# A change to a kernel

A Trainium2 kernel in raw Bass. Each change is traced through the code before it is run; then its result is given, and at the end why.

## The inputs

From the reference program:

~~~python
kernel_name = 'mk_decoder_preln_d1_seqx_r4_34af18'
~~~

The reference program's inputs, by name, type and shape:

~~~text
x: float32 [4, 512, 512]
ctx_1024: float32 [4, 512, 256]
L0_attn_Wq: float32 [512, 512]
L0_attn_bq: float32 [512]
L0_attn_Wk: float32 [512, 64]
L0_attn_bk: float32 [64]
L0_attn_Wv: float32 [512, 64]
L0_attn_bv: float32 [64]
L0_attn_Wo: float32 [512, 512]
L0_attn_bo: float32 [512]
L0_xattn_in_proj_w: float32 [512, 256]
L0_xattn_conv_w: float32 [512, 1, 4]
L0_xattn_conv_b: float32 [512]
L0_xattn_x_proj_w: float32 [48, 512]
L0_xattn_dt_proj_w: float32 [512, 16]
L0_xattn_dt_proj_b: float32 [512]
L0_xattn_A_log: float32 [512, 16]
L0_xattn_D: float32 [512]
L0_ffn_router_weight: float32 [16, 512]
L0_ffn_e_bias: float32 [16]
L0_ffn_w_up: float32 [16, 512, 256]
L0_ffn_w_down: float32 [16, 256, 512]
L0_ffn_shared_up: float32 [512, 1024]
L0_ffn_shared_down: float32 [1024, 512]
~~~

## The kernel

This version passes the check below. Parts that the changes do not touch are left out, as marked.

~~~python
import math
import concourse.bass as bass
from concourse import mybir
from contextlib import ExitStack
F32 = mybir.dt.float32
BF16 = mybir.dt.bfloat16
I32 = mybir.dt.int32
U32 = mybir.dt.uint32
ALU = mybir.AluOpType
ACT = mybir.ActivationFunctionType
AX = mybir.AxisListType
P = 128
B, T, D = 4, 512, 512
# ... lines 14 to 16 left out
NT = T // P
KD = D // P
# ... lines 19 to 21 left out
E, FE, FS = 16, 256, 1024
# ... lines 23 to 30 left out
def settle(eng, sem):
    eng.sem_inc(sem, 1)
class Track:
    def __init__(self, nc, ctx, name, names, credit=0):
        self.sem = ctx.enter_context(nc.semaphore(name))
        self.index = {n: k for k, n in enumerate(names)}
        self.n, self.credit, self.next = len(names), credit, 0
    def start(self, eng, made=0):
        if self.credit or made:
            eng.sem_inc(self.sem, self.credit * self.n + made)
    def done(self, instruction, name):
        assert self.index[name] == self.next % self.n, (name, self.next % self.n)
        self.next += 1
        instruction.then_inc(self.sem, 1)
    def wait(self, eng, it, name):
        eng.wait_ge(self.sem, (it + self.credit) * self.n + self.index[name] + 1)
class Signal:
    def __init__(self, nc, ctx, name, step=1):
        self.sem = ctx.enter_context(nc.semaphore(name))
        self.step, self.count = step, 0
    def tick(self, n):
        assert n == self.count, (n, self.count)
        self.count += 1
        return self.step
    def upto(self, n):
        return (n + 1) * self.step
def project(nc, d, keep):
    ctx = ExitStack()
    with ctx:
        def sb(name, shape, dt=F32):
            return ctx.enter_context(nc.sbuf_tensor(name, shape, dt))
# ... lines 62 to 70 left out
        ident, k_4 = keep["ident"], keep["k_4"]
# ... lines 72 to 96 left out
        bank = [ctx.enter_context(nc.psum_tensor(f"pa{i}", [P, 512], F32)) for i in range(8)]
        four = range(4)
        LAST = B - 1
# ... lines 100 to 116 left out
        s_x = [signal(f"x{b}", 16) for b in range(B)]
# ... lines 118 to 133 left out
        block = ctx.enter_context(nc.Block())
        @block.sync
        def _(sp):
            def load_x(b):
                sp.dma_start(x_rows(b), d["x"][b, :, :].rearrange("(t p) c -> p t c", p=P)).then_inc(s_x[b].sem, s_x[b].tick(0))
# ... lines 139 to 181 left out
        def _(pool):
            pool.memset(ident[:, :], 0.0).then_inc(s_const.sem, s_const.tick(0))
            pool.wait_ge(s_const.sem, s_const.upto(0))
            pool.affine_select(out=ident[:, :], in_=ident[:, :], compare_op=ALU.not_equal, fill=1.0, base=0,
                                            pattern=[[-1, P]], channel_multiplier=1).then_inc(s_const.sem, s_const.tick(1))
            pool.memset(keep["mask"][:, :], 0.0).then_inc(s_const.sem, s_const.tick(2))
            pool.wait_ge(s_const.sem, s_const.upto(2))
            pool.affine_select(out=keep["mask"][:, :], in_=keep["mask"][:, :], compare_op=ALU.is_ge, fill=MASKED,
                                            base=0, pattern=[[-1, P]], channel_multiplier=1).then_inc(s_const.sem, s_const.tick(3))
            pool.memset(xp[:, :, 0:TAPS - 1], 0.0).then_inc(s_const.sem, s_const.tick(4))
            pool.memset(eps[:, :], EPS).then_inc(s_const.sem, s_const.tick(5))
            pool.wait_ge(s_const.sem, s_const.upto(5))
            pool.tensor_copy(keep["ident_bf"][:, :], ident[:, :]).then_inc(s_const.sem, s_const.tick(6))
            groups = w_x4[:, :, :].rearrange("p k (h s c) -> p k h s c", h=2, s=2)
            def twice(first):
                return w_x[:, :, first:first + R].rearrange("p k (a c) -> p k a c", a=1).broadcast_to([P, KD, 2, R])
            pool.wait_ge(s_wx.sem, s_wx.upto(0))
            for n, (s, c, first) in enumerate(((0, 0, 0), (1, 0, 0), (0, R, R), (1, R, R + N))):
                pool.tensor_copy(groups[:, :, :, s, c:c + R], twice(first)).then_inc(pool_wx.sem, pool_wx.tick(n))
            def weigh(b):
                for j in four:
                    pool.wait_ge(dve_dt.sem, dve_dt.upto(4 * b + j))
                    if j == 0:
                        pool.wait_ge(pe_rows.sem, pe_rows.upto(b))
                    pool.wait_ge(pool_skip.sem, pool_skip.upto(4 * b + j))
                    pool.tensor_tensor(u(b, j), keep["dt"][b][:, j * T:(j + 1) * T], u(b, j), ALU.mult).then_inc(pool_du.sem, pool_du.tick(4 * b + j))
            pool.wait_ge(s_rest.sem, s_rest.upto(6))
            for b in range(B):
                if b > 0:
                    pool.wait_ge(dve_conv.sem, dve_conv.upto(CONV * (b + 1) - 1))
                    weigh(b - 1)
                    pool.wait_ge(pe_du.sem, pe_du.upto(4 * (b - 1) + 3))
                for j in four:
                    pool.wait_ge(act_silu.sem, act_silu.upto(4 * b + j))
                    pool.tensor_scalar(skipped(b, j), u(b, j), skip_d[:, j:j + 1], 0.0, ALU.mult, ALU.add).then_inc(pool_skip.sem, pool_skip.tick(4 * b + j))
        @block.tensor
        def _(pe):
# ... lines 219 to 325 left out
        def _(act):
# ... lines 327 to 338 left out
            def skip(b):
                for l in range(4 if b < LAST else 2):
                    act.wait_ge(pe_du.sem, pe_du.upto(4 * b + l))
                    act.activation(keep["acc"][:, b, l * D:(l + 1) * D], bank[l][:, :], ACT.Copy).then_inc(act_du.sem, act_du.tick(4 * b + l))
# ... lines 343 to 405 left out
        def _(dve):
            def moments(b):
                dve.wait_ge(s_x[b].sem, s_x[b].upto(0))
# ... lines 409 to 496 left out
            for l in (2, 3):
                dve.wait_ge(pe_du.sem, pe_du.upto(4 * LAST + l))
# ... lines 499 to 501 left out
def mix(nc, d, keep):
    ctx = ExitStack()
    with ctx:
        def sb(name, shape, dt=F32):
            return ctx.enter_context(nc.sbuf_tensor(name, shape, dt))
        def signal(name):
            return Signal(nc, ctx, "b_" + name)
        ident, ident_bf, mask, k_4, b_all = keep["ident"], keep["ident_bf"], keep["mask"], keep["k_4"], keep["b_all"]
# ... lines 510 to 520 left out
        def pb(name):
            return ctx.enter_context(nc.psum_tensor(name, [P, 512], F32))
# ... lines 523 to 543 left out
        turn = {}
# ... lines 545 to 554 left out
        block = ctx.enter_context(nc.Block())
        @block.sync
        def _(sp):
            def preload(n):
                if n == 0:
                    sp.wait_ge(pool_dbu.sem, pool_dbu.upto(3 * N * KD - 1))
                    sp.wait_ge(act_da.sem, act_da.upto(3 * N * KD - 1))
                    sp.dma_start(keep["bo"], d["bo"].rearrange("(a n) -> a n", a=1).broadcast_to([P, D])).then_inc(keep["s_bo"].sem, keep["s_bo"].tick(0))
                if n < KD:
                    sp.dma_start(keep["wo"][:, n, :], d["wo"][n * P:(n + 1) * P, :]).then_inc(keep["s_wo"].sem, keep["s_wo"].tick(n))
                elif n < KD + 8:
                    for q in (2 * (n - KD), 2 * (n - KD) + 1):
                        b, t = q // NT, q % NT
                        sp.dma_start(keep["x1"][b][:, t, :], d["x"][b, t * P:(t + 1) * P, :]).then_inc(keep["s_x"][b].sem, keep["s_x"][b].tick(t))
            for i in range(2, STEPS):
                sp.wait_ge(pool_dbu.sem, pool_dbu.upto(4 * (i - 2) + 3))
                sp.dma_start(b_all[i % 2][:, :], d["b_flat"][i:i + 1, :].broadcast_to([P, T])).then_inc(s_b_all[i % 2].sem, s_b_all[i % 2].tick(i // 2))
                if i >= STEPS - 14:
                    preload(i - (STEPS - 14))
        @block.gpsimd
        def _(pool):
            def last_batch(j):
                dt, du = [keep[n][B - 1][:, j * T:(j + 1) * T] for n in ("dt", "du")]
                pool.tensor_tensor(du, dt, du, ALU.mult).then_inc(pool_du.sem, pool_du.tick(j))
            def weigh(unit):
                i, k = unit // KD, unit % KD
                if unit == (B - 1) * N * KD:
                    pool.wait_ge(pool_du.sem, pool_du.upto(KD - 1))
                if k == 0:
                    pool.wait_ge(s_b_all[i % 2].sem, s_b_all[i % 2].upto(i // 2))
                if unit >= 4:
                    pool.wait_ge(dve_scan.sem, dve_scan.upto(unit - 4))
                pool.tensor_tensor(dbu[:, k, :], keep["du"][i // N][:, k * T:(k + 1) * T], b_all[i % 2][:, :], ALU.mult).then_inc(pool_dbu.sem, pool_dbu.tick(unit))
            def add(n):
                i, t = n // 2, 2 * (n % 2) + 1
                pool.wait_ge(act_cy.sem, act_cy.upto(n))
                if n >= 2:
                    pool.wait_ge(pool_acc.sem, pool_acc.upto(n - 2))
                acc = keep["acc"][:, i // N, t * D:(t + 1) * D]
                pool.tensor_tensor(acc, acc, cy[n % 2][:, :], ALU.add).then_inc(pool_acc.sem, pool_acc.tick(n))
            def with_bias(t):
                if t == 0:
                    pool.wait_ge(keep["s_bo"].sem, keep["s_bo"].upto(0))
                    pool.wait_ge(keep["s_x"][0].sem, keep["s_x"][0].upto(NT - 1))
                pool.tensor_tensor(x1[:, t, :], x1[:, t, :], keep["bo"], ALU.add).then_inc(pool_xb.sem, pool_xb.tick(t))
            weigh(0)
            weigh(1)
            for g in range(UNITS + 3):
                if g + 1 < UNITS:
                    weigh(2 * g + 2)
                if 0 <= g - 3 < UNITS:
                    add(g - 3)
                if g + 1 < UNITS:
                    weigh(2 * g + 3)
                if g < KD:
                    last_batch(g)
                if g == UNITS + 1:
                    with_bias(0)
                elif g == UNITS + 2:
                    for t in range(1, NT):
                        with_bias(t)
        @block.tensor
        def _(pe):
            def scores(unit):
# ... lines 619 to 626 left out
                for x in range(2):
                    r = (2 * half + x) * DH
                    last = pe.matmul(sc[:, x, 0:n], keep["attn"][r:r + DH, b, m * T + j * P:m * T + (j + 1) * P],
                                     k_4[r:r + DH, b, m // 2, 0:n], start=False, stop=True, skip_group_check=True)
                last.then_inc(pe_s.sem, pe_s.tick(unit))
            def turn_prob(unit, part):
# ... lines 633 to 635 left out
                if turn[unit, part] >= 1:
                    pe.wait_ge(act_turn.sem, act_turn.upto(turn[unit, part] - 1))
                for n, x in enumerate(heads_of(unit, part)):
                    for t in range(j + 1):
                        at = (n * (j + 1) + t) * P
                        last = pe.transpose(tb[:, at:at + P], prob[:, x, off[j] + t * P:off[j] + (t + 1) * P], ident[:, :])
                last.then_inc(pe_turn.sem, pe_turn.tick(turn[unit, part]))
# ... lines 643 to 654 left out
            def spread(quad):
                pe.wait_ge(dve_rinv.sem, dve_rinv.upto(quad))
                if turn["r", quad] >= 1:
                    pe.wait_ge(act_turn.sem, act_turn.upto(turn["r", quad] - 1))
                for j in range(NT):
                    for h in range(4):
                        last = pe.matmul(tb[h * DH:(h + 1) * DH, j * P:(j + 1) * P], rinv[:, h, j:j + 1].broadcast_to([P, DH]),
                                         ident[:, :], start=True, stop=True)
                last.then_inc(pe_turn.sem, pe_turn.tick(turn["r", quad]))
            def turn_state(n, which):
# ... lines 665 to 671 left out
                for k in range(KD):
                    last = pe.transpose(yb[which][:, k * P:(k + 1) * P], state[i % 2][:, k, t * P:(t + 1) * P], ident[:, :])
                last.then_inc(pe_y.sem, pe_y.tick(2 * n + which))
            def project_out(first, end):
                for n in range(first, end):
# ... lines 677 to 682 left out
                    last = pe.matmul(out_bank[t], keep["attn"][:, 0, k * T + t * P:k * T + (t + 1) * P], keep["wo"][:, k, :],
# ... lines 684 to 726 left out
        @block.scalar
        def _(act):
# ... lines 729 to 741 left out
            def turned(unit, part):
                n = (unit % NT + 1) * P
                first, heads = heads_of(unit, part)[0], len(heads_of(unit, part))
                act.wait_ge(pe_turn.sem, pe_turn.upto(turn[unit, part]))
                if part == 0 and unit >= 2:
                    act.wait_ge(pe_pv.sem, pe_pv.upto(unit - 2))
                act.activation(prob_t[unit % 2][:, first * n:(first + heads) * n], tb[:, 0:heads * n], ACT.Copy).then_inc(act_turn.sem, act_turn.tick(turn[unit, part]))
            def spread(quad):
                act.wait_ge(pe_turn.sem, pe_turn.upto(turn["r", quad]))
                if quad >= 1:
                    act.wait_ge(dve_out.sem, dve_out.upto(quad - 1))
                act.activation(r_all[:, :], tb[:, :], ACT.Copy).then_inc(act_turn.sem, act_turn.tick(turn["r", quad]))
# ... lines 754 to 781 left out
        @block.vector
        def _(dve):
# ... lines 784 to 794 left out
            def weigh_c(n):
# ... lines 796 to 799 left out
                acc = keep["acc"][:, i // N, t * D:(t + 1) * D]
                dve.scalar_tensor_tensor(acc, yb[0][:, :], keep["c_flat"][:, i * NT + t:i * NT + t + 1], acc, ALU.mult, ALU.add).then_inc(dve_acc.sem, dve_acc.tick(n))
            def normalize(quad):
                b, m = quad // NT, quad % NT
                dve.wait_ge(pe_pv.sem, pe_pv.upto(8 * quad + 7))
                dve.wait_ge(act_turn.sem, act_turn.upto(turn["r", quad]))
                dve.tensor_tensor(keep["attn"][:, b, m * T:(m + 1) * T], ob[:, :], r_all[:, :], ALU.mult).then_inc(dve_out.sem, dve_out.tick(quad))
# ... lines 807 to 831 left out
class Router:
    def __init__(self, nc, ctx, keep, r, room):
        self.keep, self.r = keep, r
# ... lines 835 to 861 left out
        self.base = sb("base", [P, TT + 1, E])
# ... lines 863 to 877 left out
        self.s_bias = ctx.enter_context(nc.semaphore("d_bias"))
        self.s_const = ctx.enter_context(nc.semaphore("d_const"))
        self.s_chain = ctx.enter_context(nc.semaphore("d_chain"))
        self.s_exp = ctx.enter_context(nc.semaphore("d_exp"))
        self.s_count = ctx.enter_context(nc.semaphore("d_count"))
        self.s_prefix = ctx.enter_context(nc.semaphore("d_prefix"))
        self.s_inverse = ctx.enter_context(nc.semaphore("d_inverse"))
        self.s_token = ctx.enter_context(nc.semaphore("d_token"))
        self.links = 0
    def constants(self, pool):
        pool.memset(self.before_bf[:, :], 1.0).then_inc(self.s_const, 1)
        pool.wait_ge(self.s_const, 1)
        pool.affine_select(out=self.before_bf[:, :], in_=self.before_bf[:, :], compare_op=ALU.is_ge, fill=0.0, base=-1,
# ... lines 891 to 893 left out
        pool.memset(self.base[:, 0, :], 0.0).then_inc(self.s_const, 1)
        for out, pattern, first, per_partition in (
# ... lines 896 to 898 left out
            pool.iota(out[:, :], pattern, base=first, channel_multiplier=per_partition,
# ... lines 900 to 979 left out
    def place(self, dve, psum_before, psum_all):
        r, TT = self.r, B * NT
        hot, scratch, tmp, tile_id = [h[:, :, :] for h in self.hot], self.scratch, self.tmp, self.tile_id
        row_start, base, n_tiles, tile_end, ones, slot_f = self.row_start, self.base, self.n_tiles, self.tile_end, self.ones, self.slot_f
# ... lines 984 to 993 left out
        for t in range(TT):
            tt(base[:, t + 1, :], total[:, t, :], base[:, t, :], ALU.add)
        count = base[:, TT, :]
# ... lines 997 to 1002 left out
        link(dve.tensor_scalar(r["expert_i"][:, :], tile_id[:, :], float(E - 1), None, ALU.min))
        tt(n_tiles[:, :], tile_end[:, :], n_tiles[:, :], ALU.subtract)
        link(dve.tensor_scalar(n_tiles[:, :], n_tiles[:, :], float(P), None, ALU.mult))
        tt(tmp[:, :, :], psum_before[:, 0:TT * E].rearrange("p (t e) -> p t e", e=E), base[:, 0:TT, :], ALU.add)
# ... lines 1007 to 1025 left out
    def tokens(self, dve, psum):
# ... lines 1027 to 1036 left out
        dve.tensor_tensor(self.r["pair_i"][:, :], pair, none, ALU.add).then_inc(self.r["s_routed"], 1)
def close(nc, d, keep, r):
    ctx = ExitStack()
    with ctx:
        def sb(name, shape, dt=F32):
            return ctx.enter_context(nc.sbuf_tensor(name, shape, dt))
        def signal(name, step=1):
            return Signal(nc, ctx, "c_" + name, step)
        ident, attn = keep["ident"], keep["attn"]
        FK = FS // P
        w_flat = r["w_all"][:, :, :].rearrange("p e c -> p (e c)")
        U = r["w_all"].shape[2]
        def place(e, n, inner):
            return w_flat[:, e * U:(e + n) * U].rearrange("p (k c) -> p k c", c=inner)
        wo = keep["wo"]
        s_up = place(2, 2, FS)
        s_down = place(4, 2, D)
        h_t = place(9, 2, T)
        r["h_last"] = [attn[:, 0, m * T:(m + 1) * T] for m in range(EARLY)] \
            + [attn[:, 3, (m + 2) * T:(m + 3) * T] for m in range(2)] + [r["late"][:, m * T:(m + 1) * T] for m in range(4)]
        r["s_down_last"] = [attn[:, 1, m * D:(m + 1) * D] for m in range(EARLY)] \
            + [attn[:, 2 + m // 4, m % 4 * D:(m % 4 + 1) * D] for m in range(FK - EARLY)]
        def hidden(b, m):
            return h_t[:, m, :] if b < LAST else r["h_last"][m]
# ... lines 1061 to 1064 left out
        z = [attn[:, b, :].rearrange("p (t c) -> p t c", c=D) for b in range(B)]
        bo = keep["bo"]
        logit_t = r["w_all"][:, 13, 0:T]
# ... lines 1068 to 1073 left out
        bank = [ctx.enter_context(nc.psum_tensor(f"pc{i}", [P, 512], F32)) for i in range(8)]
        router = Router(nc, ctx, keep, r, [r["w_all"][:, e, :] for e in (7, 13, 0, 1)])
        four, eight = range(4), range(FK)
        LAST = B - 1
        s_wo, s_bo, s_x = keep["s_wo"], keep["s_bo"], keep["s_x"]
        s_up_in = signal("s_up", 16)
        s_keep = signal("keep", 16)
# ... lines 1081 to 1083 left out
        pe_wo, pe_zt, pe_nt, pe_lg, pe_lt, pe_up, pe_down = [signal("pe_" + n) for n in ("wo", "zT", "nT", "lg", "lT", "up", "down")]
        act_sd1, act_silu, act_sd2, act_nt, act_relu = [signal("act_" + n) for n in ("sd1", "silu", "sd2", "nT", "relu")]
        dve_x1, dve_st1, dve_ag1, dve_rs1, dve_z, dve_g, dve_x2, dve_st2, dve_ag2, dve_rs2, dve_n, dve_lt, dve_lg, dve_base = [
            signal("dve_" + n) for n in ("x1", "st1", "ag1", "rs1", "z", "g", "x2", "st2", "ag2", "rs2", "n", "lT", "lg", "base")]
        pool_xb, pool_sq = signal("pool_xb"), signal("pool_sq")
        pe_late, act_first = signal("pe_late"), signal("act_first")
        def down_bank(b, t):
# ... lines 1091 to 1107 stand in the diff
            sp.dma_start(s_up[:, :, :], d["s_up"].rearrange("(k p) n -> p k n", p=P)).then_inc(s_up_in.sem, s_up_in.tick(0))
            sp.dma_start(s_down, d["s_down"].rearrange("(k p) n -> p k n", p=P)).then_inc(s_down_in[0].sem, s_down_in[0].tick(0))
            save(0)
            sp.wait_ge(pe_wo.sem, pe_wo.upto(4 * (LAST - 1) + 3))
            expert(12)
            sp.wait_ge(pool_xb.sem, pool_xb.upto(4 * (LAST - 1) + 3))
            expert(15)
            for b in range(1, B):
                save(b)
            sp.wait_ge(s_keep.sem, s_keep.upto(B - 1))
            sp.wait_ge(pe_nt.sem, pe_nt.upto(4 * LAST + 3))
            for m in eight:
                sp.dma_start(weights(LAST, m), d["s_down"][m * P:(m + 1) * P, :]).then_inc(s_down_in[1].sem, s_down_in[1].tick(m))
            sp.wait_ge(pe_up.sem, pe_up.upto(FK * 2 - 1))
            expert(6)
            expert(8)
            sp.wait_ge(pe_down.sem, pe_down.upto(4 * 2 - 1))
            expert(4)
            expert(5)
            sp.wait_ge(pe_up.sem, pe_up.upto(FK * 3 - 1))
            expert(11)
            sp.wait_ge(r["s_routed"], 1)
            for e in (0, 1, 7, 13):
                expert(e)
            sp.wait_ge(pe_up.sem, pe_up.upto(FK * B - 1))
            for e in (14, 2, 3):
# ... lines 1134 to 1141 stand in the diff
            pool.memset(w_r[:, :, :], 0.0).then_inc(s_const.sem, s_const.tick(1))
            pool.wait_ge(s_bo.sem, s_bo.upto(0))
            for b in range(1, B):
                pool.wait_ge(s_x[b].sem, s_x[b].upto(NT - 1))
                for t in four:
                    pool.tensor_tensor(x1[b][:, t, :], x1[b][:, t, :], bo, ALU.add).then_inc(pool_xb.sem, pool_xb.tick(4 * (b - 1) + t))
            router.constants(pool)
            def square(b):
                for m in eight:
                    pool.wait_ge(act_relu.sem, act_relu.upto(FK * b + m))
                    pool.tensor_tensor(hidden(b, m), hidden(b, m), hidden(b, m), ALU.mult).then_inc(pool_sq.sem, pool_sq.tick(FK * b + m))
            for b in range(LAST):
                square(b)
            pool.wait_ge(r["s_routed"], 1)
            pool.wait_ge(s_keep.sem, s_keep.upto(B - 1))
            for i in range(2):
# ... lines 1158 to 1163 stand in the diff
                for t in range(first, end):
                    if b > 1:
                        pe.wait_ge(dve_x1.sem, dve_x1.upto(4 * (b - 2) + t))
                    for k in four:
                        last = pe.matmul(bank[t][:, :], attn[:, b, k * T + t * P:k * T + (t + 1) * P], wo[:, k, :], start=(k == 0), stop=(k == 3))
                    last.then_inc(pe_wo.sem, pe_wo.tick(4 * (b - 1) + t))
            def turn_z(b, first):
                pe.wait_ge(act_silu.sem, act_silu.upto(4 * b + 3))
                for l in (first, first + 1):
                    if 4 * b + l >= 2:
                        pe.wait_ge(dve_g.sem, dve_g.upto(4 * b + l - 2))
                    for t in four:
                        last = pe.transpose(bank[4 + l % 2][:, t * P:(t + 1) * P], z[b][:, t, l * P:(l + 1) * P], ident[:, :])
                    last.then_inc(pe_zt.sem, pe_zt.tick(4 * b + l))
            def turn_n(b, first):
# ... lines 1179 to 1181 left out
                for k in (first, first + 1):
                    if 4 * b + k >= 2:
                        pe.wait_ge(act_nt.sem, act_nt.upto(4 * b + k - 2))
                    for t in four:
                        last = pe.transpose(bank[6 + k % 2][:, t * P:(t + 1) * P], z[b][:, t, k * P:(k + 1) * P], ident[:, :])
                    last.then_inc(pe_nt.sem, pe_nt.tick(4 * b + k))
# ... lines 1188 to 1192 left out
            def turn_logits(b):
                pe.wait_ge(dve_lt.sem, dve_lt.upto(b))
                settle(pe, s_settle_pe.sem)
                for t in four:
                    last = pe.transpose(bank[7][:, t * P:(t + 1) * P], logit_t[:, t * P:(t + 1) * P], ident[:, :])
                last.then_inc(pe_lt.sem, pe_lt.tick(b))
            def up(b, first, end):
                for m in range(first, end):
                    n = FK * b + m
                    if n >= 2:
                        pe.wait_ge(act_relu.sem, act_relu.upto(n - 2))
                    else:
                        pe.wait_ge(dve_x1.sem, dve_x1.upto(4 * (LAST - 1) + n))
# ... lines 1206 to 1208 left out
            def down(b, t):
                out = down_bank(b, t)
                if b == 0 and t >= 2:
                    pe.wait_ge(dve_base.sem, dve_base.upto(t - 2))
                elif b == 1:
                    pe.wait_ge(dve_base.sem, dve_base.upto(4 * b - 1))
                if b == 1 and t >= 2:
                    pe.wait_ge(dve_lg.sem, dve_lg.upto(LAST))
                for m in eight:
                    if t == 0:
                        pe.wait_ge(pool_sq.sem, pool_sq.upto(FK * b + m))
                    last = pe.matmul(out[:, :], hidden(b, m)[:, t * P:(t + 1) * P], weights(b, m), start=(m == 0), stop=(m == FK - 1))
                last.then_inc(pe_down.sem, pe_down.tick(4 * b + t))
            def down_by_part(b):
                pe.wait_ge(s_down_in[1].sem, s_down_in[1].upto(FK - 1))
                pe.wait_ge(dve_base.sem, dve_base.upto(4 * b - 1))
                for m in eight:
                    pe.wait_ge(pool_sq.sem, pool_sq.upto(FK * b + m))
                    for t in four:
                        last = pe.matmul(down_bank(b, t)[:, :], hidden(b, m)[:, t * P:(t + 1) * P], weights(b, m), start=(m == 0), stop=(m == FK - 1))
                        if m == FK - 1:
# ... lines 1230 to 1241 stand in the diff
                for t in four:
                    if t == NT - 1:
                        pe.wait_ge(act_first.sem, act_first.upto(0))
                    for m in range(EARLY):
                        last = pe.matmul(down_bank(b, t)[:, :], hidden(b, m)[:, t * P:(t + 1) * P], weights(b, m), start=(m == 0), stop=(m == EARLY - 1))
                    last.then_inc(pe_down.sem, pe_down.tick(4 * b + t))
# ... lines 1248 to 1261 left out
            up(0, 0, 2)
            turn_logits(0)
            turn_z(1, 0)
            up(0, 2, 3)
            turn_z(1, 2)
            up(0, 3, 5)
            turn_z(2, 0)
            up(0, 5, 6)
            turn_n(1, 0)
            turn_z(2, 2)
            up(0, 6, 7)
            turn_n(1, 2)
            up(0, 7, 8)
            logits(1)
            pe.wait_ge(s_down_in[0].sem, s_down_in[0].upto(0))
            pe.wait_ge(dve_x1.sem, dve_x1.upto(4 * (LAST - 1) + 3))
# ... lines 1278 to 1287 left out
            up(1, 0, 2)
            turn_logits(2)
            turn_n(3, 0)
            up(1, 2, 3)
            turn_n(3, 2)
            up(1, 3, 5)
            logits(3)
            up(1, 5, 8)
# ... lines 1296 to 1298 left out
            pe.wait_ge(dve_g.sem, dve_g.upto(4 * LAST + 3))
            router.count(pe, bank[4][:, 0:256], bank[4][:, 256:512])
            up(2, 0, 8)
            router.collect(pe, bank[5])
            up(3, 0, 8)
# ... lines 1304 to 1309 stand in the diff
            def first_deviation(b):
                act.wait_ge(dve_ag1.sem, dve_ag1.upto(4 * b + 3))
                act.activation(rstd[0][b % 2][:, :], mean_var[0][b % 2][:, :, 1], ACT.Sqrt, bias=eps[:, 0:1]).then_inc(act_sd1.sem, act_sd1.tick(b))
            def second_deviation(b):
# ... lines 1314 to 1319 left out
            def turned(b, first):
                act.wait_ge(dve_x2.sem, dve_x2.upto(4 * b + 3))
                for k in (first, first + 1):
                    act.wait_ge(pe_nt.sem, pe_nt.upto(4 * b + k))
                    act.activation(norm_t[b][:, k, :], bank[6 + k % 2][:, :], ACT.Copy).then_inc(act_nt.sem, act_nt.tick(4 * b + k))
            def relu(b, first, end):
                for m in range(first, end):
                    act.wait_ge(pe_up.sem, pe_up.upto(FK * b + m))
                    if 0 < b < LAST:
                        act.wait_ge(pe_down.sem, pe_down.upto(4 * b - 1))
                    act.activation(hidden(b, m), bank[m % 2][:, :], ACT.Relu).then_inc(act_relu.sem, act_relu.tick(FK * b + m))
# ... lines 1331 to 1358 left out
            act.wait_ge(dve_lg.sem, dve_lg.upto(LAST))
            router.exponent(act)
            relu(2, 0, 8)
            act.wait_ge(s_keep.sem, s_keep.upto(B - 1))
# ... lines 1363 to 1370 stand in the diff
                return keep["acc"][:, b, t * D:(t + 1) * D]
            def project_out(b, first, end):
                for t in range(first, end):
                    if b > 0:
# ... lines 1375 to 1422 left out
            def base(b, t):
                dve.wait_ge(pe_down.sem, pe_down.upto(4 * b + t))
                dve.tensor_tensor(acc(b, t), down_bank(b, t)[:, :], acc(b, t), ALU.add).then_inc(dve_base.sem, dve_base.tick(4 * b + t))
# ... lines 1426 to 1448 left out
            base(0, 0)
            gate(3)
            base(0, 1)
            normalize_n(3)
            base(0, 2)
            copy_logits(2)
            base(0, 3)
            add_logits(2)
            copy_logits(3)
            add_logits(3)
            router.choose(dve)
            for t in four:
                base(1, t)
# ... lines 1462 to 1470 stand in the diff
        def sb(name, shape, dt=F32):
            return ctx.enter_context(nc.sbuf_tensor(name, shape, dt))
        r = {
            "w_all": keep["w_all"],
            "weight": [sb(f"weight{k}", [P, B * NT])[:, :] for k in range(2)],
# ... lines 1476 to 1482 stand in the diff
            "s_x": [ctx.enter_context(nc.semaphore(f"e_x{s}")) for s in range(3)],
# ... lines 1484 to 1492 stand in the diff
    FK = FE // P
    TT = B * NT
# ... lines 1495 to 1505 stand in the diff
    s_o = ctx.enter_context(nc.semaphore("e_out"))
    pe_m = Track(nc, ctx, "e_pe_main", ["up0", "up1"], 2)
    pe_x = Track(nc, ctx, "e_pe_x", ["xT"], 2)
    pe_l = Track(nc, ctx, "e_pe_lag", ["down"], 2)
    act_x = Track(nc, ctx, "e_act_x", ["xT"], 2)
    act_l = Track(nc, ctx, "e_act_lag", ["y"], 2)
    dve_m = Track(nc, ctx, "e_dve_main", ["relu", "sq"], 2)
    dve_w = Track(nc, ctx, "e_dve_weights", ["up0", "up1"])
    pair = Track(nc, ctx, "e_pair", ["first", "second"], 2)
# ... lines 1515 to 1526 stand in the diff
            sp.dma_start(back[t], d["sorted_y"][2 * t * P:2 * (t + 1) * P, :].rearrange("(p k) c -> p (k c)", k=2)).then_inc(s_g[t], 16)
        with sp.Fori(0, B) as b:
            for t in range(NT):
# ... lines 1530 to 1537 stand in the diff
            pool.indirect_dma_start(out=x_in[i % XB], out_offset=None, in_=d["norm_rows"],
                                    in_offset=bass.IndirectOffsetOnAxis(ap=r["token_i"][:, i:i + 1], axis=0))\
                .then_inc(s_x[i % XB], 16)
        def store(i):
            act_l.wait(pool, i, "y")
            pool.indirect_dma_start(out=d["sorted_y"][0:2 * B * T, :], in_=y[i % 2], in_offset=None, bounds_check=2 * B * T - 1, oob_is_err=False,
                                    out_offset=bass.IndirectOffsetOnAxis(ap=r["pair_i"][:, i:i + 1], axis=0))\
                .then_inc(s_y[i % 2], 16)
        load(2)
        load(3)
        for i in range(SLOT_TILES):
# ... lines 1549 to 1561 stand in the diff
            if main:
                act_x.wait(pe, i, "xT")
                dve_m.wait(pe, i - 2, "relu")
                for f in range(FK):
                    dve_w.wait(pe, i, f"up{f}")
                    for k in range(KD):
# ... lines 1568 to 1583 stand in the diff
                    last = pe.matmul(bank[6 + s1][:, :], h_t[s1][:, f * P:(f + 1) * P], r["w_all"][:, e, KD * FE + f * D:KD * FE + (f + 1) * D],
                                     start=(f == 0), stop=(f == FK - 1))
                pe_l.done(last, "down")
        run(step)
        act_x.wait(pe, LAST, "xT")
        dve_m.wait(pe, LAST, "sq")
        for t in range(NT):
# ... lines 1591 to 1598 stand in the diff
            ahead, main, lag = parts
            s1 = 1 - s
            if ahead:
                pe_x.wait(act, i + 1, "xT")
                pe_m.wait(act, i - 1, "up1")
                act_x.done(act.activation(x_t[s1], bank[s1][:, :], ACT.Copy), "xT")
            if lag:
                pe_l.wait(act, i - 1, "down")
                if i >= 3:
# ... lines 1608 to 1635 stand in the diff
                dve_m.done(dve.tensor_scalar(h_t[s], bank[2 + s][:, 0:FE], 0.0, None, ALU.max), "relu")
                dve_m.wait(dve, i, "relu")
                dve_m.done(dve.tensor_tensor(h_t[s], h_t[s], h_t[s], ALU.mult), "sq")
        run(step)
        for t in range(TT):
            dve.wait_ge(s_g[t], 16)
            acc = keep["acc"][:, t // NT, (t % NT) * D:(t % NT + 1) * D]
            if t // NT == B - 1:
                dve.wait_ge(s_late_out.sem, s_late_out.upto(t % NT))
                dve.tensor_tensor(acc, bank[t % NT][:, :], acc, ALU.add).then_inc(s_late_add.sem, s_late_add.tick(t % NT))
                dve.wait_ge(s_late_add.sem, s_late_add.upto(t % NT))
            for k in range(2):
                if k == 1:
# ... lines 1649 to 1654 stand in the diff
            return ctx.enter_context(nc.sbuf_tensor(name, shape, dt))
        keep = {
            "ident": sb("ident", [P, P]),
            "ident_bf": sb("ident_bf", [P, P], BF16),
            "mask": sb("mask", [P, P], BF16),
            "logits": sb("logits", [P, B, NT * E]),
            "acc": sb("acc", [P, B, NT * D]),
            "attn": sb("attn", [P, B, NT * D]),
        }
        keep["w_all"] = sb("w_all", [P, E, SLOT])
        keep["arena"] = keep["w_all"][:, :, :].rearrange("p e c -> p (e c)")
        keep["wo"] = keep["w_all"][:, 12, :].rearrange("p (k c) -> p k c", c=D)
        keep["x1"] = [keep["w_all"][:, e, :].rearrange("p (t c) -> p t c", c=D) for e in (6, 8, 11, 14)]
        keep["bo"] = keep["w_all"][:, 15, 0:D]
        keep["s_wo"], keep["s_bo"] = [Signal(nc, ctx, n + "_in", 16) for n in ("wo", "bo")]
        keep["s_x"] = [Signal(nc, ctx, f"x_again{b}", 16) for b in range(B)]
        keep["s_settle"], keep["s_settle_pe"] = Signal(nc, ctx, "settle"), Signal(nc, ctx, "settle_pe")
        keep["s_late_out"], keep["s_late_add"] = Signal(nc, ctx, "late_out"), Signal(nc, ctx, "late_add")
        with ExitStack() as scan:
            def sb2(name, shape, dt=F32):
                return scan.enter_context(nc.sbuf_tensor(name, shape, dt))
            keep["dt"] = [keep["w_all"][:, e, :] for e in (6, 8, 11, 0)]
            keep["du"] = [keep["w_all"][:, e, :] for e in (12, 14, 15, 1)]
# ... lines 1678 to 1688 left out
def kernel(**inputs):
# ... lines 1690 to 1695 left out
    ins = {
# ... lines 1697 to 1704 left out
        "w_up": a["L0_ffn_w_up"], "w_down": a["L0_ffn_w_down"],
# ... lines 1706 to 1713 left out
    d["out"] = nc.dram_tensor("out_dram", (B, T, D), F32, kind="ExternalOutput").ap()
# ... lines 1715 to 1720 left out
    d["norms"] = nc.dram_tensor("norms", (B, T, D), F32, kind="Internal").ap()
    d["norm_rows"] = d["norms"].rearrange("b t c -> (b t) c")
    d["sorted_y"] = nc.dram_tensor("sorted_y", (SLOTS, D), F32, kind="Internal").ap()
# ... lines 1724 to 1727 left out
~~~

## The check

Each version is built for the chip and then run in the instruction-level simulator with its race detector on. The run must end, and the outputs must be finite and agree with the reference within bounds. A version can fail by a data race, a semaphore race, a deadlock, NaN or inf, wrong values, a read of memory that it has not written, or a refusal by the build. The simulator fills memory that was never written with NaN and refuses most reads of bytes that still belong to an earlier tile.

## Change 1, to the kernel above

~~~diff
--- before.py
+++ after.py
@@ -1091,17 +1091,22 @@
             if b == LAST:
                 return bank[(1, 4, 5, 0)[t]]
             return bank[2 + t % 2 + 4 * (t // 2)] if b > 0 else bank[2 + t % 2]
+        routed = tiles(nc, d, keep, ctx, r, bank, dve_base)
         block = ctx.enter_context(nc.Block())
         @block.sync
         def _(sp):
             def save(b):
                 sp.wait_ge(dve_n.sem, dve_n.upto(4 * b + 3))
                 sp.dma_start(d["norms"][b, :, :].rearrange("(t p) c -> p t c", p=P), z[b]).then_inc(s_keep.sem, s_keep.tick(b))
+            def expert_up(e):
+                sp.dma_start(r["w_all"][:, e, 0:KD * FE].rearrange("p (k n) -> p k n", k=KD),
+                             d["w_up"][e, :, :].rearrange("(k p) n -> p k n", p=P)).then_inc(r["s_w_up"], 16)
+            def expert_down(e):
+                sp.dma_start(r["w_all"][:, e, KD * FE:].rearrange("p (k n) -> p k n", k=FE // P),
+                             d["w_down"][e, :, :].rearrange("(k p) n -> p k n", p=P)).then_inc(r["s_w_down"], 16)
             def expert(e):
-                sp.dma_start(r["w_all"][:, e, 0:KD * FE].rearrange("p (k n) -> p k n", k=KD),
-                             d["w_up"][e, :, :].rearrange("(k p) n -> p k n", p=P)).then_inc(r["s_w"], 16)
-                sp.dma_start(r["w_all"][:, e, KD * FE:].rearrange("p (k n) -> p k n", k=FE // P),
-                             d["w_down"][e, :, :].rearrange("(k p) n -> p k n", p=P)).then_inc(r["s_w"], 16)
+                expert_up(e)
+                expert_down(e)
             sp.wait_ge(s_const.sem, s_const.upto(1))
             sp.dma_start(w_r[:, :, 0:E], d["w_r"].rearrange("(k p) n -> p k n", p=P)).then_inc(s_w_r.sem, s_w_r.tick(0))
             sp.dma_start(router.bias[:, :], d["e_bias"].rearrange("(a n) -> a n", a=1).broadcast_to([P, E])).then_inc(router.s_bias, 16)
@@ -1134,8 +1139,11 @@
                 expert(e)
             sp.wait_ge(pe_late.sem, pe_late.upto(0))
             expert(9)
+            sp.wait_ge(pe_late.sem, pe_late.upto(1))
+            expert_up(10)
             sp.wait_ge(pe_down.sem, pe_down.upto(4 * LAST - 1))
-            expert(10)
+            expert_down(10)
+            routed["sync"](sp)
         @block.gpsimd
         def _(pool):
             pool.memset(eps[:, :], EPS).then_inc(s_const.sem, s_const.tick(0))
@@ -1158,6 +1166,9 @@
                 pool.indirect_dma_start(out=r["x_first"][:, i, :], out_offset=None, in_=d["norm_rows"],
                                         in_offset=bass.IndirectOffsetOnAxis(ap=r["token_i"][:, i:i + 1], axis=0)).then_inc(r["s_x"][i], 16)
             square(LAST)
+            pool.wait_ge(pe_late.sem, pe_late.upto(2))
+            pool.wait_ge(pe_down.sem, pe_down.upto(4 * LAST + 3))
+            routed["gpsimd"](pool)
         @block.tensor
         def _(pe):
             def project_out(b, first, end):
@@ -1230,12 +1241,14 @@
                             last.then_inc(pe_down.sem, pe_down.tick(4 * b + t))
                     if m == FK // 2 - 1:
                         last.then_inc(pe_late.sem, pe_late.tick(0))
+                    if m == FK // 2 + 1:
+                        last.then_inc(pe_late.sem, pe_late.tick(1))
             def turn_first():
                 pe.wait_ge(act_relu.sem, act_relu.upto(FK * B - 1))
                 pe.wait_ge(r["s_x"][0], 16)
                 for k in four:
                     last = pe.transpose(bank[0][:, k * P:(k + 1) * P], r["x_first"][:, 0, k * P:(k + 1) * P], ident[:, :])
-                last.then_inc(pe_late.sem, pe_late.tick(1))
+                last.then_inc(pe_late.sem, pe_late.tick(2))
             def down_first_parts(b):
                 pe.wait_ge(r["s_routed"], 1)
                 pe.wait_ge(pool_sq.sem, pool_sq.upto(FK * b + EARLY - 1))
@@ -1304,6 +1317,7 @@
             down_by_part(2)
             turn_first()
             down_first_parts(3)
+            routed["tensor"](pe)
         @block.scalar
         def _(act):
             act.wait_ge(s_const.sem, s_const.upto(1))
@@ -1363,8 +1377,9 @@
             relu(3, 0, 4)
             act.wait_ge(r["s_routed"], 1)
             relu(3, 4, 8)
-            act.wait_ge(pe_late.sem, pe_late.upto(1))
+            act.wait_ge(pe_late.sem, pe_late.upto(2))
             act.activation(r["x_t"][0], bank[0][:, :], ACT.Copy).then_inc(act_first.sem, act_first.tick(0))
+            routed["scalar"](act)
         @block.vector
         def _(dve):
             def acc(b, t):
@@ -1462,9 +1477,15 @@
             router.place(dve, bank[4][:, 0:256], bank[4][:, 256:512])
             router.inverse(dve)
             router.tokens(dve, bank[5])
-            for b in range(2, B):
-                for t in four:
-                    base(b, t)
+            for t in four:
+                base(2, t)
+            dve.wait_ge(s_keep.sem, s_keep.upto(B - 1))
+            dve.wait_ge(pe_nt.sem, pe_nt.upto(4 * LAST + 3))
+            dve.wait_ge(r["s_routed"], 1)
+            routed["first_weights"](dve)
+            for t in four:
+                base(LAST, t)
+            routed["vector"](dve)
 def experts(nc, d, keep):
     ctx = ExitStack()
     with ctx:
@@ -1476,7 +1497,8 @@
             "expert_i": sb("expert_i", [P, SLOT_TILES], I32),
             "token_i": sb("token_i", [P, SLOT_TILES], U32),
             "pair_i": sb("pair_i", [P, SLOT_TILES], U32),
-            "s_w": ctx.enter_context(nc.semaphore("d_weights")),
+            "s_w_up": ctx.enter_context(nc.semaphore("d_weights_up")),
+            "s_w_down": ctx.enter_context(nc.semaphore("d_weights_down")),
             "s_routed": ctx.enter_context(nc.semaphore("d_routed")),
             "x_first": sb("x_first", [P, 2, D]),
             "late": sb("late", [P, LATE]),
@@ -1484,9 +1506,7 @@
         }
         r["x_t"] = [keep["attn"][:, 0, (2 + s) * D:(3 + s) * D] for s in range(2)]
         close(nc, d, keep, r)
-        with ExitStack() as inner:
-            tiles(nc, d, keep, inner, r)
-def tiles(nc, d, keep, ctx, r):
+def tiles(nc, d, keep, ctx, r, bank, dve_base):
     def sb(name, shape, dt=F32):
         return ctx.enter_context(nc.sbuf_tensor(name, shape, dt))
     ident = keep["ident"]
@@ -1495,11 +1515,10 @@
     x_in = [r["x_first"][:, 0, :], r["x_first"][:, 1, :], keep["attn"][:, 1, 0:D]]
     XB = len(x_in)
     x_t = r["x_t"]
-    w_up = [keep["attn"][:, 1, (1 + f) * D:(2 + f) * D].rearrange("p (k c) -> p k c", c=P) for f in range(FK)]
-    h_t = [keep["attn"][:, 1, 3 * D + s * FE:3 * D + (s + 1) * FE] for s in range(2)]
+    w_up = [keep["attn"][:, 1, (2 + f) * D:(3 + f) * D].rearrange("p (k c) -> p k c", c=P) for f in range(FK)]
+    h_t = [keep["attn"][:, 1, D + s * FE:D + (s + 1) * FE] for s in range(2)]
     y = [keep["attn"][:, 0, s * D:(s + 1) * D] for s in range(2)]
     back = [r["w_all"][:, t, 0:2 * D] for t in range(TT)]
-    bank = [ctx.enter_context(nc.psum_tensor(f"pe{i}", [P, 512], F32)) for i in range(8)]
     s_x = r["s_x"]
     s_y = [ctx.enter_context(nc.semaphore(f"e_y{s}")) for s in range(2)]
     s_g = [ctx.enter_context(nc.semaphore(f"e_g{s}")) for s in range(TT)]
@@ -1515,12 +1534,11 @@
     s_late_out, s_late_add = keep["s_late_out"], keep["s_late_add"]
     FK_S = FS // P
     LAST = SLOT_TILES - 1
-    block = ctx.enter_context(nc.Block())
+    BASES = 4 * (B - 1)
     def run(step):
         for i in range(SLOT_TILES + 1):
             step(i, i % 2, (i + 1 < SLOT_TILES, 0 <= i < SLOT_TILES, 0 < i))
-    @block.sync
-    def _(sp):
+    def sync(sp):
         sp.wait_ge(s_y[0], 16 * (LAST // 2 + 1))
         sp.wait_ge(s_y[1], 16 * (LAST // 2))
         for t in range(TT):
@@ -1530,8 +1548,7 @@
                 pair.wait(sp, b * NT + t, "second")
                 sp.dma_start(d["out"][b, t * P:(t + 1) * P, :], keep["acc"][:, b, t * D:(t + 1) * D]).then_inc(s_o, 16)
         sp.wait_ge(s_o, 16 * TT)
-    @block.gpsimd
-    def _(pool):
+    def gpsimd(pool):
         def load(i):
             if i >= XB:
                 pe_x.wait(pool, i - XB, "xT")
@@ -1549,13 +1566,20 @@
             if i + 4 < SLOT_TILES:
                 load(i + 4)
             store(i)
-    @block.tensor
-    def _(pe):
+    def tensor(pe):
         pe_m.start(pe)
         pe_x.start(pe, 1)
         pe_l.start(pe)
-        def expert(i):
-            return pe.value_load(r["expert_i"][0:1, i:i + 1], min_val=0, max_val=E - 1)
+        def turn(i):
+            s = i % 2
+            pe.wait_ge(s_x[i % XB], (i // XB) * 16 + 16)
+            act_x.wait(pe, i - 2, "xT")
+            if i <= 2:
+                pe.wait_ge(dve_base.sem, dve_base.upto(BASES + (0 if i == 1 else NT - 1)))
+            for k in range(KD):
+                last = pe.transpose(bank[s][:, k * P:(k + 1) * P], x_in[i % XB][:, k * P:(k + 1) * P], ident[:, :])
+            pe_x.done(last, "xT")
+        turn(1)
         def step(i, s, parts):
             ahead, main, lag = parts
             s1 = 1 - s
@@ -1568,16 +1592,12 @@
                         last = pe.matmul(bank[2 + s][:, f * P:(f + 1) * P], w_up[f][:, k, :], x_t[s][:, k * P:(k + 1) * P],
                                          start=(k == 0), stop=(k == KD - 1))
                     pe_m.done(last, f"up{f}")
-            if ahead:
-                pe.wait_ge(s_x[(i + 1) % XB], ((i + 1) // XB) * 16 + 16)
-                act_x.wait(pe, i - 1, "xT")
-                for k in range(KD):
-                    last = pe.transpose(bank[s1][:, k * P:(k + 1) * P], x_in[(i + 1) % XB][:, k * P:(k + 1) * P], ident[:, :])
-                pe_x.done(last, "xT")
+            if ahead and i > 0:
+                turn(i + 1)
             if lag:
                 if i == 1:
-                    pe.wait_ge(r["s_w"], 16 * 2 * E)
-                e = expert(i - 1)
+                    pe.wait_ge(r["s_w_down"], 16 * E)
+                e = expert_of(pe, i - 1)
                 dve_m.wait(pe, i - 1, "sq")
                 act_l.wait(pe, i - 3, "y")
                 for f in range(FK):
@@ -1591,8 +1611,7 @@
             for m in range(EARLY, FK_S):
                 last = pe.matmul(bank[t][:, :], r["h_last"][m][:, t * P:(t + 1) * P], r["s_down_last"][m], start=(m == EARLY), stop=(m == FK_S - 1))
             last.then_inc(s_late_out.sem, s_late_out.tick(t))
-    @block.scalar
-    def _(act):
+    def scalar(act):
         act_x.start(act, 1)
         act_l.start(act)
         def step(i, s, parts):
@@ -1608,28 +1627,28 @@
                     act.wait_ge(s_y[s1], (i - 1) // 2 * 16)
                 act_l.done(act.activation(y[s1], bank[6 + s1][:, :], ACT.Copy), "y")
         run(step)
-    @block.vector
-    def _(dve):
+    def expert_of(eng, i):
+        return eng.value_load(r["expert_i"][0:1, i:i + 1], min_val=0, max_val=E - 1)
+    def take(dve, e, i, f):
+        if i > 0:
+            pe_m.wait(dve, i - 1, f"up{f}")
+        up = r["w_all"][:, e, 0:KD * FE].rearrange("p (k c) -> p k c", c=FE)
+        dve_w.done(dve.tensor_copy(w_up[f], up[:, :, f * P:(f + 1) * P]), f"up{f}")
+    def first_weights(dve):
+        dve.wait_ge(r["s_w_up"], 16 * E)
+        e = expert_of(dve, 0)
+        for f in range(FK):
+            take(dve, e, 0, f)
+    def vector(dve):
         dve_m.start(dve)
         pair.start(dve)
-        def expert(i):
-            return dve.value_load(r["expert_i"][0:1, i:i + 1], min_val=0, max_val=E - 1)
-        def take(e, i, f):
-            if i > 0:
-                pe_m.wait(dve, i - 1, f"up{f}")
-            up = r["w_all"][:, e, 0:KD * FE].rearrange("p (k c) -> p k c", c=FE)
-            dve_w.done(dve.tensor_copy(w_up[f], up[:, :, f * P:(f + 1) * P]), f"up{f}")
-        dve.wait_ge(r["s_w"], 16 * 2 * E)
-        e = expert(0)
-        for f in range(FK):
-            take(e, 0, f)
         def step(i, s, parts):
             ahead, main, lag = parts
             s1 = 1 - s
             if ahead:
-                e = expert(i + 1)
+                e = expert_of(dve, i + 1)
                 for f in range(FK):
-                    take(e, i + 1, f)
+                    take(dve, e, i + 1, f)
             if main:
                 pe_m.wait(dve, i, "up1")
                 pe_l.wait(dve, i - 2, "down")
@@ -1649,6 +1668,7 @@
                     pair.wait(dve, t, "first")
                 pair.done(dve.scalar_tensor_tensor(acc, back[t][:, k * D:(k + 1) * D], r["weight"][k][:, t:t + 1], acc, ALU.mult, ALU.add),
                           ("first", "second")[k])
+    return {"sync": sync, "gpsimd": gpsimd, "tensor": tensor, "scalar": scalar, "vector": vector, "first_weights": first_weights}
 def decoder_layer(nc, d):
     with ExitStack() as ctx:
         def sb(name, shape, dt=F32):
~~~

### Trace

1. The hunks, in order.
- `tiles(...)` is now called inside `close`, before the block. `expert` splits into up and down halves with semaphores `s_w_up` and `s_w_down`.
- Sync: `expert_up(10)` follows `pe_late.upto(1)`, `expert_down(10)` follows `pe_down.upto(11)`, then `routed["sync"]`.
- Pool: two waits before `routed["gpsimd"]`.
- PE: `pe_late` tick 1 at m=5; `turn_first` becomes tick 2; `routed["tensor"]`.
- ACT: wait index 2; `routed["scalar"]`.
- DVE: `base(2,*)`, three waits, `first_weights`, `base(3,*)`, `routed["vector"]`.
- `w_up` moves to attn[1] 2D:4D and `h_t` to attn[1] D:2D. The `pe{i}` banks are dropped for `bank`.
- The second block and its barrier go. `turn(i)` replaces the ahead transposes, and `turn(1)` precedes step 0.

2. Sizes. `h_last` needs FK=8 entries: EARLY+2+4, so EARLY=2. `s_down_last[0:2]` is attn[1] 0:2D, and the rest is attn[2] and attn[3] 0:2D. A slot is U = KD*FE + 2*D = 1024+1024 = 2048 floats.

3. Does `expert_up(10)` overwrite hidden rows still in use? `place(9, 2, T)` gives m=0..3 in slot 9 and m=4..7 in slot 10. The up half is floats 0:1024 of slot 10, that is m=4,5. The increment `if m == FK // 2 + 1` sits on the last matmul of m=5, t=3, and PE matmuls complete in order. `hidden(3, m)` lies elsewhere. The down half is m=6,7 and waits for `pe_down` 12, which is raised at m=7. Both halves are covered. No matmul gets two increments, since `pe_down` ticks only at m=7.

4. `pe_late` ticks 0, 1, 2 are in trace order: m=3, m=5, `turn_first`. ACT waits for 3, which is the transpose into bank 0. The old sync wait `upto(0)` still means m=3, covering slot 9.

5. Weight counts. Experts issued: 12, 15, 6, 8, 4, 5, 11, 0, 1, 7, 13, 14, 2, 3, 9, 10, which is 16. Each semaphore reaches 256 = 16*E, and both waits ask for the full total, so partial DMA increments cannot satisfy them early. PE waits for `s_w_down` at i==1 before its first down read, and DVE waits for `s_w_up` before `take`. No printed line still uses `s_w`.

6. Could `first_weights` overwrite live data at attn[1] 2D:4D? The old contents are z[1]. Its readers are `save(1)`, closed by `s_keep.upto(3)` = 64, and `turn_n(1)`, closed by `pe_nt.upto(15)`. `turn_z(1)` came earlier on PE. The part of `s_down_last` in attn[1] stops at 2D, so PE's `down_first_parts(3)` reads 0:2D while DVE writes above it. With the old placement (D:3D) the overlap would have been real; the move removes it.

7. `h_t` at D:2D overlays `s_down_last[1]`. Its first write is the relu of step 0 on DVE, after `base(3,3)` waited for `pe_down` 16. All reads by `down_by_part(2)` and `down_first_parts(3)` are finished.

8. `x_in[2]` is attn[1] 0:D, or `s_down_last[0]`. `load(2)` follows the Pool wait `pe_down.upto(4 * LAST + 3)`. `load(3)` writes `x_first[0]`: its `pe_x.wait(0)` asks for 3, which `pe_x.start(pe, 1)` gives by a plain sequencer increment that by itself proves nothing about `turn_first`, though PE had waited for `act_first` before it. The added `pe_late.upto(2)` proves it. It also puts the second raise of `s_x[0]` after PE's wait for 16.

9. ACT has the same weakness: `act_x.start(act, 1)` raises 3 possibly before the `x_t[0]` copy finishes, and PE step 0 asks for 3. PE has already waited for `act_first.upto(0)` before t=3 of `down_first_parts`, and that increment is on the activation itself. The read of `x_t[0]` is ordered. `x_t[1]` lies in attn[0] 3D:4D, former z[0], and ACT waited for `s_keep` full.

10. PSUM without the barrier. `down_bank(3, t)` is 1, 4, 5, 0; for b=2 it is 2, 3, 6, 7.
- `turn(1)` writes bank 1 after `dve_base.upto(12)` = 13, so `base(3,0)` has read bank 1, and all of `base(2,*)` have read 2, 3, 6, 7.
- Step 0 writes bank 2, step 1 bank 3, and the lag of step 1 bank 6: all after that wait.
- `turn(2)` writes bank 0 after `dve_base` 16, which is `base(3,3)`.
- Banks 4 and 5 have no writer in the routed part. Late output into 0..3 follows `act_x` and `dve_m` for the last tile.

No bank is shared at once.

11. Track counts. `pe_x.start` gives 3 and `turn(1)` makes 4; ACT step 0 waits (1+2)+1 = 4. `turn(1)` waits `act_x` at -1, which is 2; `turn(2)` waits for 3; `turn(3)` waits for 4, after the bank 1 copy. `pe_m.start` gives 4; DVE's `take(1, 0)` waits for 5, the up0 of tile 0. A middle trip i=5: `turn(6)` waits `act_x` at 4, the previous reader of bank 0. On the last tile `ahead` is false, so turns cover 1..SLOT_TILES-1 once each. `dve_w` has no credit, and its first two increments come from `first_weights`.

12. Can DVE's early wait for all up weights deadlock? It needs sync to pass `pe_late` 2, hence `down_by_part(2)`, which asks for `dve_base` 8 (`base(1,3)`, earlier on DVE), `pool_sq`, and `s_down_in[1]`. Before it, `up(3,...)` needs `relu(3, 4..)`, which needs `s_routed`, raised by `router.tokens` before the new DVE wait. Nothing there asks for `base(3,*)`.

After it, `down_first_parts(3)` needs `act_first`, `pool_sq` and `s_routed`, nothing that DVE does after its new wait. `turn(1)` waits for DVE, whose `base(3,0)` waits for PE work issued earlier. Pool's new waits need only PE work ahead of `turn(1)`. No cycle.

13. `value_load` on DVE reads `expert_i` after `r["s_routed"]`; PE waited for the same in `down_first_parts`. `y[0]`, `y[1]` overlay `h_last[0:2]`, and ACT writes them after `pe_l`, behind the PE reads. `back[t]` overwrites w_all only after all `s_y` stores, behind every weight read.

14. Names and space. `dve_base`, `bank`, `r["h_last"]` and `r["x_t"]` all exist before the `tiles` call. `expert_of` and `take` are closures, defined before any call. The diff shows no new SBUF tensor in `tiles`, and eight banks instead of two sets in turn. The coexisting semaphores, by the printed lists, are roughly a hundred against the 256 on the core, of which some are reserved. The definitions of `weights` and `norm_t` are left out, but the waits around slots 4, 5, 6, 8, 11 are unchanged.

15. Weighing. Every ordering that the removed barrier gave has a wait in its place, and no fault was found. The riskiest new access is the DVE copy into attn[1] 2D:4D while PE still works on the last batch; `dve.wait_ge(s_keep.sem, s_keep.upto(B - 1))` with the `pe_nt` wait closes it. The forecast is a pass, with small doubt over left-out aliases.

Verdict before the run: it passes the check (chance of passing: 86 in 100).

### Result

The version failed with a data race.

~~~text
RaceCondition: Single-core race (core 0)
READ(attn) without proper synchronization with prior op WRITE(attn) which is Pool instruction #491, but this READ is only synchronized with Pool instructions through #490.
Prior Instruction I-10430 :  PL TensorTensor wait:S[c_act_relu]>=27 out=[dt.float32@attn_set+7168:[[8192, 128], [1, 512]]] in=[dt.float32@attn_set+7168:[[8192, 128], [1, 512]], dt.float32@attn_set+7168:[[8192, 128], [1, 512]]] op=AluOpType.mult  update:S[c_pool_sq]++1
Current Instruction I-13557 :  PE Matmult wait:S[e_dve_main]>=98 out=[dt.float32@pc0_set:[[512, 128], [1, 512]]] in=[dt.float32@attn_set+4096:[[8192, 128], [1, 512]], dt.float32@attn_set+7168:[[8192, 128], [1, 128]]] start_tensor_calc=True stop_tensor_calc=False tile_size=(128, 128) tile_position=(0, 0) 
~~~

## Trying a fix

The PE matmul reads `attn` at 7168 = 3*2048 + 1024, which is `h_last[2]`. Pool's square of `hidden(3, 2)`, whose `c_act_relu` wait is 8*3 + 2 + 1 = 27, wrote it. PE's last Pool wait, `pool_sq.upto(FK * b + EARLY - 1)`, asks for 26 and covers only m=0,1. The late loop `for m in range(EARLY, FK_S)` reads m=2..7; `e_dve_main` at 98 comes from DVE and does not cover those squares. The removed block barrier ordered all six; `routed["tensor"](pe)` now follows without it. A repair can make PE wait for `pool_sq` 32. `tiles` is not given `pool_sq`, so the place is `close`, just before that call; one wait covers `attn[3]` and `r["late"]` rows alike.

~~~diff
--- before.py
+++ after.py
@@ -1318,4 +1318,5 @@
             turn_first()
             down_first_parts(3)
+            pe.wait_ge(pool_sq.sem, pool_sq.upto(FK * B - 1))
             routed["tensor"](pe)
         @block.scalar
~~~

The wait asks for 32, the total of four batches of eight squares, so every late read follows its write. `square(LAST)` needs only ACT's relus, and these precede `act_first`, which PE has already awaited; Pool's new waits come after the squares, so no cycle forms. No semaphore or memory is added. The remaining risk is another dependency of the removed barrier in the final DVE additions, which the first fault may have hidden. Chance of passing: 88 in 100.

The patched version passed the check.

The pass confirms that the added wait closes the reported race; the patched version was not run on a chip. It cures the fault but holds `turn(1)` and step 0 too, though neither reads the rows of the last squares. The same wait just before `for m in range(EARLY, FK_S)`, with `pool_sq` passed to `tiles`, would suffice. "`square(LAST)` needs only ACT's relus" leaves out that Pool, in program order, first waits for `s_routed` and `s_keep`; ACT also awaits both before `act_first`, so the conclusion that no cycle forms stands.

## Why change 1 failed

Engines are ordered only by semaphores, and by the Trainium skill's "GPSIMD Engine Reference" consecutive Pool instructions are no barrier between its cores. In the check, PE's waits on gathers that Pool issued later do not prove the squares complete. The end of `close`'s block gave that order before the change. With all the tiles run in between, stale data on a chip looks unlikely, yet nothing guaranteed the order.

The trace in hindsight. Step 15 claimed that "Every ordering that the removed barrier gave has a wait in its place", but no step had listed those orderings. Step 10 came to the late matmuls with "Late output into 0..3 follows `act_x` and `dve_m`", checked only their output banks, and never asked who wrote their inputs. Step 2 had found `EARLY`=2 and the entry count of `h_last`, but it placed only `s_down_last`. Step 12 named `pool_sq` as a need of `down_first_parts(3)` without evaluating it.

Setting that wait's value, 26, beside 32, the count to which `square(LAST)` brings `pool_sq`, would have shown the gap. Step 13 asked when the rows under `y` could be overwritten, but not when the remaining rows of `h_last` became ready. The bank orderings of step 10 and the absence of a cycle in step 12 hold.

To carry over. When a block boundary between two phases is removed, take every operand that the second phase reads or writes, inputs as well as output banks. For each, find the last earlier write, and before an overwrite or in a PSUM bank also the earlier reads, and check that a wait or an explicit drain, direct or through another engine, covers its completion: for the access of a compute instruction, a value waited for must reach the value which that access, or a later compute instruction of its engine, raises.
